# A change to a kernel

A Trainium2 kernel in raw Bass for eight cores. Each change is traced through the code before it is run; then its result is given, and at the end why.

## The inputs

From the reference program:

~~~python
kernel_name = 'mk_cond_seq_d2_seqx_r4_761d6d'
~~~

The reference program's inputs, by name, type and shape, before any split over the cores:

~~~text
x: float32 [8, 256, 512]
itok_B_17_1546: int32 [8]
itok_B_1_2: int32 [8]
_lenS: int32 [8]
L0_cond_Wq: float32 [512, 512]
L0_cond_Wk: float32 [512, 512]
L0_cond_Wv: float32 [512, 512]
L0_cond_Wp: float32 [512, 512]
L0_cond_bp: float32 [512]
L0_cond_cW1: float32 [512, 2048]
L0_cond_cb1: float32 [2048]
L0_cond_cW2: float32 [2048, 512]
L0_cond_cb2: float32 [512]
L0_cond_mW1: float32 [1024, 2048]
L0_cond_mb1: float32 [2048]
L0_cond_mW2: float32 [2048, 512]
L0_cond_mb2: float32 [512]
L1_cond_W_down: float32 [3, 512, 256]
L1_cond_b_down: float32 [3, 256]
L1_cond_W_up: float32 [3, 256, 512]
L1_cond_b_up: float32 [3, 512]
L1_cond_gamma: float32 [3, 512]
L1_cond_beta: float32 [3, 512]
~~~

## The kernel

This version passes the check below.

~~~python
import numpy as np
import concourse.bass as bass
import concourse.mybir as mybir
from contextlib import ExitStack
NCORES = 8
T, V, H, K, R = 256, 512, 2048, 256, 3
LN_EPS = 1e-5
SCORE_SCALE = float(V) ** -0.5
P = 128
VC, KC, QT = V // P, K // P, T // P
HC = H // P
UNIT = VC * V
PIECE = UNIT // 2
GRP = 2 * P
ATT_UNITS, CMS_UNITS, MOD_UNITS = 4, HC // 2, 3 * HC // 4
ADAPTER = ATT_UNITS + CMS_UNITS + MOD_UNITS
RAW_SLOTS, SPLIT_SLOTS = 6, 5
FINE = 3
EDGES = [[0, V // 2, V, 2 * V, 3 * V, 4 * V], [0, V, 2 * V, 3 * V, 4 * V], [0, V, 2 * V, 3 * V, 4 * V]]
LAG = 4
GRID, OFF = 512, 192
H_SLOTS = LAG + 2
LAST = 3
CB1, MB1, BP, CB2, MB2 = 0, HC, 2 * HC, 2 * HC + VC, 2 * HC + 2 * VC
COLS = 2 * HC + 3 * VC
DMA = 16
WARM_UP, REWARM = 24, 10
Q_BANK, K_BANK, S_BANK, V_BANK, PT_BANK = (0, 1, 2, 3), (4, 5, 6, 7), (0, 1), (2, 3), 4
O_BANK = HID_BANK = (5, 6, 7, 0)
ATT_BANK = SUM_BANK = (1, 2, 3, 4)
DOWN_BANK, Y_BANK = (5, 6), (7, 0)
def pieces_before(u):
    return sum(len(EDGES[n]) - 1 if n < FINE else 2 for n in range(u))
def build_program():
    F32, F32R, I32 = mybir.dt.float32, mybir.dt.float32r, mybir.dt.int32
    ALU, ACT, AX = mybir.AluOpType, mybir.ActivationFunctionType, mybir.AxisListType
    nc = bass.Bass("TRN2", target_bir_lowering=False)
    xT = nc.dram_tensor("xT", [VC, P, T], F32, kind="ExternalInput").ap()
    front = nc.dram_tensor("front_weights", [FINE, P * UNIT], F32, kind="ExternalInput").ap()
    weights = nc.dram_tensor("weights", [ADAPTER - FINE, P, UNIT], F32, kind="ExternalInput").ap()
    cols_in = nc.dram_tensor("bias_cols", [P, COLS], F32, kind="ExternalInput").ap()
    tags_in = nc.dram_tensor("code_role", [P, 2], I32, kind="ExternalInput").ap()
    adapters = nc.dram_tensor("adapters", [R * P, UNIT], F32, kind="ExternalInput").ap()
    downs = nc.dram_tensor("down_bias", [R * P, KC], F32, kind="ExternalInput").ap()
    norms = nc.dram_tensor("norm_rows", [R, 3 * V], F32, kind="ExternalInput").ap()
    out = nc.dram_tensor("out", [T, V], F32, kind="ExternalOutput").ap()
    out_v = out.rearrange("(q p) v -> q p v", p=P)
    top = [(nc.sbuf_base + 31) // 32 * 32]
    def sb(name, shape, dt, beside=None):
        if beside is not None:
            top[0] += (beside + OFF - top[0]) % GRID
        size = 4
        for n in shape[1:]:
            size *= n
        at = top[0]
        top[0] += (size + 31) // 32 * 32
        assert top[0] <= nc.sbuf_usable_end, (name, top[0])
        return nc.alloc_sbuf_tensor_at(name, shape, dt, offset=at)
    slots = top[0]
    raw = sb("raw", [P, RAW_SLOTS, UNIT], F32)
    w_hi = sb("w_hi", [P, SPLIT_SLOTS, UNIT], F32R)
    w_lo = sb("w_lo", [P, SPLIT_SLOTS, UNIT], F32R)
    x = sb("x", [P, VC, T], F32)
    AP_ = sb("attn_pair", [P, VC, 2, T], F32R, slots)
    cols = sb("cols", [P, COLS], F32)
    tags = sb("tags", [P, 2], I32)
    feature = sb("feature", [P, VC], I32)
    cms_b = sb("cms_bias", [P, VC], F32)
    lane = sb("lane", [P, 1], I32)
    row = sb("adapter_row", [P, 1], I32)
    role = sb("role", [P, 1], I32)
    ident = sb("ident", [P, P], F32)
    ident_r = sb("ident_r", [P, P], F32R)
    two_rows = sb("two_rows", [P, P], F32)
    two_rows_r = sb("two_rows_r", [P, P], F32R)
    nmax = sb("minus_max", [P, QT], F32)
    psums = sb("prob_sum", [P, QT], F32)
    rsum = sb("prob_scale", [P, QT], F32)
    bd = sb("b_down", [P, KC], F32)
    stats = sb("ln_stats", [P, QT, 6], F32)
    mv = sb("ln_mean_var", [P, QT, 2], F32)
    rstd = sb("ln_rstd", [P, QT], F32)
    half = sb("minus_half", [P, 1], F32)
    eps = sb("eps", [P, 1], F32)
    zeros = sb("zeros", [P, T], F32R)
    woken = sb("woken", [P, 1], F32)
    shared = top[0]
    XP = sb("x_pair", [P, VC, 2, T], F32R, slots)
    q_at = top[0]
    QP = sb("q_pair", [P, VC, 2, T], F32R)
    KP = sb("k_pair", [P, VC, 2, T], F32R, q_at)
    v_at = top[0]
    VP = sb("v_pair", [P, 2, QT, V], F32R)
    probs = sb("probs", [P, QT, T], F32)
    PT = sb("probsT_pair", [P, QT, 2, T], F32R, v_at)
    OP = sb("o_pair", [P, VC, 2, T], F32R, slots - OFF)
    top[0] = shared
    hid = sb("hidden", [P, 4, T], F32)
    HP = sb("hidden_pair", [P, H_SLOTS, 2, T], F32R, slots)
    cms = sb("cms", [P, VC, T], F32)
    CP = sb("cms_pair", [P, VC, 2, T], F32R, slots)
    rest = sb("x_plus_cms", [P, VC, T], F32)
    gam = sb("y_gamma", [P, QT, V], F32)
    res = sb("result", [P, QT, V], F32)
    z, ZP = cms, CP
    ahid = sb("adapter_hidden", [P, KC, T], F32)
    AH = sb("adapter_hidden_pair", [P, KC, 2, T], F32R)
    norm = sb("norm", [P, 3, V], F32)
    up = sb("b_up_pair", [P, V], F32R)
    with ExitStack() as es:
        bank = [es.enter_context(nc.psum_tensor(f"bank{i}", [P, V], F32)) for i in range(8)]
        def sem(name):
            return es.enter_context(nc.semaphore(name))
        def tokens(i):
            return bank[i][:, 0:T]
        x_in = [sem(f"x_in{k}") for k in range(VC)]
        fine_in = [[sem(f"unit{u}_in{j}") for j in range(len(EDGES[u]) - 1)] for u in range(FINE)]
        raw_in = [sem(f"raw_in{i}") for i in range(RAW_SLOTS)]
        cols_sem, tags_sem, down_in, norm_in = sem("cols_in"), sem("tags_in"), sem("down_in"), sem("norm_in")
        adapter_in = sem("adapter_in")
        x_hi = [sem(f"x_hi{k}") for k in range(VC)]
        x_lo, split_hi, split_lo = (sem(n) for n in ("x_lo", "split_hi", "split_lo"))
        const_made, rows_made, zeros_made, consts, row_made = sem("const_made"), sem("rows_made"), sem("zeros_made"), sem("consts"), sem("row_made")
        hot_done, cms_b_done = sem("hot_done"), sem("cms_b_done")
        q_done, q_hi, q_lo = sem("q_done"), sem("q_hi"), sem("q_lo")
        k_done, k_hi, k_lo = sem("k_done"), sem("k_hi"), sem("k_lo")
        v_done, v_hi, v_lo = sem("v_done"), sem("v_hi"), sem("v_lo")
        s_done, max_done, exp_done, rsum_done, probs_done = (
            sem(n) for n in ("s_done", "max_done", "exp_done", "rsum_done", "probs_done"))
        pt_done, pt_hi, pt_lo = sem("pt_done"), sem("pt_hi"), sem("pt_lo")
        o_done, o_hi, o_lo = sem("o_done"), sem("o_hi"), sem("o_lo")
        a_done, a_hi, a_lo = sem("a_done"), sem("a_hi"), sem("a_lo")
        l1_done, act_done, h_lo, l2_done = (sem(n) for n in ("l1_done", "act_done", "h_lo", "l2_done"))
        c_done, cms_done, c_hi, c_lo = (sem(n) for n in ("c_done", "cms_done", "c_hi", "c_lo"))
        rest_done, rest_b, m_done = sem("rest_done"), sem("rest_b"), sem("m_done")
        t_done, z_done, z_hi, z_lo = sem("t_done"), sem("z_done"), sem("z_hi"), sem("z_lo")
        up_hi, up_lo, dn_done, ah_hi, ah_done, ah_lo, y_done = (
            sem(n) for n in ("up_hi", "up_lo", "dn_done", "ah_hi", "ah_done", "ah_lo", "y_done"))
        st_done, mv_done, var_done, rstd_done, yg_done, res_done = (
            sem(n) for n in ("st_done", "mv_done", "var_done", "rstd_done", "yg_done", "res_done"))
        stored = sem("stored")
        block = es.enter_context(nc.Block())
        def second_done(s):
            if s % HC >= HC - LAST:
                return (c_done, VC) if s < HC else (m_done, VC)
            return l2_done, s + 1 - s // HC * LAST
        def freed(u):
            if u < ATT_UNITS:
                return ((q_done, VC), (k_done, VC), (v_done, QT), (a_done, VC))[u]
            if u < ATT_UNITS + CMS_UNITS:
                return second_done(2 * (u - ATT_UNITS) + 1)
            four, which = divmod(u - ATT_UNITS - CMS_UNITS, 3)
            return (l1_done, HC + 4 * four + 2 * which + 2) if which < 2 else second_done(HC + 4 * four + 3)
        def both(u):
            return [(u, 0), (u, 1)]
        with_chunk = {s: [(ATT_UNITS + 2 + s // 2, s % 2)] for s in range(LAG + 2, HC)}
        with_chunk.update({s: [(ATT_UNITS + 2 + (s + 1) // 2, (s + 1) % 2)] for s in range(LAG + 1)})
        with_chunk[LAG + 1] = []
        m0 = ATT_UNITS + CMS_UNITS
        turn = both(m0 + 2) + both(m0 + 3)
        with_chunk.update({HC: [(m0 + 4, 0)], HC + 1: [(m0 + 4, 1)], HC + 2: [(m0 + 5, 0)], HC + 3: [(m0 + 5, 1)],
                           HC + 4: [(m0 + 6, 0)], HC + 5: [(m0 + 6, 1)], HC + 6: [], HC + 7: both(m0 + 7),
                           HC + 8: both(m0 + 8), HC + 9: both(m0 + 9), HC + 10: [], HC + 11: both(m0 + 10),
                           HC + 12: both(m0 + 11), HC + 13: both(m0 + 12), HC + 14: [], HC + 15: []})
        V_HALVES = [slice(0, V // 2), slice(V // 2, V)]
        PARTS = [[(1, slice(0, V))], [(2, slice(0, V // 2)), (3, slice(V // 2, V))]]
        def span(u, j):
            at = slice(EDGES[u][j], EDGES[u][j + 1]) if u < FINE else slice(j * PIECE, (j + 1) * PIECE)
            return at, pieces_before(u) + j + 1
        def load_piece(queue, u, j):
            at, _ = span(u, j)
            piece = front[u, P * at.start:P * at.stop].rearrange("(p n) -> p n", p=P)
            queue.dma_start(raw[:, u, at], piece).then_inc(fine_in[u][j], DMA)
        @block.sync
        def _(sp):
            for k in range(VC):
                sp.dma_start(x[:, k, :], xT[k]).then_inc(x_in[k], DMA)
                if k + 2 < len(fine_in[0]):
                    load_piece(sp, 0, k + 2)
            for u in range(1, FINE):
                for j in range(len(fine_in[u])):
                    load_piece(sp, u, j)
            for u in range(FINE, ADAPTER):
                if u >= RAW_SLOTS:
                    sp.wait_ge(split_lo, pieces_before(u - RAW_SLOTS + 1))
                sp.dma_start(raw[:, u % RAW_SLOTS, :], weights[u - FINE]).then_inc(raw_in[u % RAW_SLOTS], DMA)
                if u == FINE:
                    sp.dma_start(cols[:, :], cols_in).then_inc(cols_sem, DMA)
                    sp.dma_start(tags[:, :], tags_in).then_inc(tags_sem, DMA)
            for q in range(QT):
                for n, at in PARTS[q]:
                    sp.wait_ge(res_done, n)
                    sp.dma_start(out_v[q, :, at], res[:, q, at]).then_inc(stored, DMA)
            sp.wait_ge(stored, PARTS[-1][-1][0] * DMA)
        @block.gpsimd
        def _(pool):
            nc.gpsimd.memset(ident[:, :], 0.0).then_inc(const_made, 1)
            nc.gpsimd.memset(two_rows[:, :], 0.0).then_inc(const_made, 1)
            pool.wait_ge(const_made, 2)
            nc.gpsimd.affine_select(out=ident[:, :], in_=ident[:, :], compare_op=ALU.not_equal, fill=1.0, base=0,
                                    pattern=[[-1, P]], channel_multiplier=1).then_inc(const_made, 1)
            nc.gpsimd.iota(feature[:, :], pattern=[[P, VC]], base=0, channel_multiplier=1).then_inc(const_made, 1)
            nc.gpsimd.iota(lane[:, :], pattern=[[0, 1]], base=0, channel_multiplier=1).then_inc(const_made, 1)
            nc.gpsimd.memset(half[:, :], -0.5).then_inc(const_made, 1)
            nc.gpsimd.memset(eps[:, :], LN_EPS).then_inc(const_made, 1)
            pool.wait_ge(row_made, 2)
            pool.wait_ge(split_lo, pieces_before(ADAPTER - RAW_SLOTS + 1))
            nc.gpsimd.indirect_dma_start(raw[:, ADAPTER % RAW_SLOTS, :], None, adapters,
                                         bass.IndirectOffsetOnAxis(row[:, 0:1], 0)).then_inc(adapter_in, DMA)
            nc.gpsimd.indirect_dma_start(bd[:, :], None, downs,
                                         bass.IndirectOffsetOnAxis(row[:, 0:1], 0)).then_inc(down_in, DMA)
            pool.wait_ge(l1_done, 1)
            nc.gpsimd.indirect_dma_start(norm[:, :, :].rearrange("p a v -> p (a v)"), None, norms,
                                         bass.IndirectOffsetOnAxis(role[:, 0:1], 0)).then_inc(norm_in, DMA)
            pool.wait_ge(cms_done, VC)
            for k in range(VC):
                pool.wait_ge(x_in[k], DMA)
            nc.gpsimd.tensor_tensor(rest[:, :, :], cms[:, :, :], x[:, :, :], ALU.add).then_inc(rest_done, 1)
            for q in range(QT):
                pool.wait_ge(mv_done, q + 1)
                nc.gpsimd.tensor_tensor(rstd[:, q:q + 1], mv[:, q, 1:2], eps[:, :], ALU.add).then_inc(var_done, 1)
                pool.wait_ge(var_done, q + 1)
                nc.gpsimd.tensor_tensor(rstd[:, q:q + 1], rstd[:, q:q + 1], half[:, :], ALU.pow).then_inc(rstd_done, 1)
        @block.scalar
        def _(act):
            def copy(dst, src, done, **more):
                nc.scalar.activation(dst, src, ACT.Copy, **more).then_inc(done, 1)
            def split(u, j):
                if u >= SPLIT_SLOTS and j == 0:
                    act.wait_ge(*freed(u - SPLIT_SLOTS))
                if u < FINE:
                    act.wait_ge(fine_in[u][j], DMA)
                elif u == ADAPTER:
                    act.wait_ge(adapter_in, DMA)
                else:
                    act.wait_ge(raw_in[u % RAW_SLOTS], (u // RAW_SLOTS + (u % RAW_SLOTS >= FINE)) * DMA)
                at, _ = span(u, j)
                copy(w_hi[:, u % SPLIT_SLOTS, at], raw[:, u % RAW_SLOTS, at], split_hi)
            load_piece(act, 0, 0)
            load_piece(act, 0, 1)
            act.wait_ge(zeros_made, 1)
            nc.scalar.activation(woken[:, :], zeros[:, 0:1].bitcast(F32), ACT.Copy)
            split(0, 0)
            split(0, 1)
            for k in range(1, VC):
                act.wait_ge(x_in[k], DMA)
                copy(XP[:, k, 0, :], x[:, k, :], x_hi[k])
                split(0, k + 1)
            for j in range(len(fine_in[1])):
                split(1, j)
            for f in range(VC):
                act.wait_ge(q_done, f + 1)
                copy(QP[:, f, 0, :], tokens(Q_BANK[f]), q_hi, scale=SCORE_SCALE)
            for f in range(VC):
                act.wait_ge(k_done, f + 1)
                copy(KP[:, f, 0, :], tokens(K_BANK[f]), k_hi)
                if f == 1:
                    split(2, 0)
            for j in range(1, VC):
                split(2, j)
            for q in range(QT):
                act.wait_ge(max_done, q + 1)
                nc.scalar.activation(probs[:, q, :], tokens(S_BANK[q]), ACT.Exp, bias=nmax[:, q:q + 1],
                                     accum_out=psums[:, q:q + 1]).then_inc(exp_done, 1)
            split(3, 0)
            split(3, 1)
            act.wait_ge(v_done, 1)
            copy(VP[:, 0, 0, :], bank[V_BANK[0]][:, :], v_hi)
            act.wait_ge(pt_done, 1)
            copy(PT[:, :, 0, :], bank[PT_BANK][:, :].rearrange("p (c t) -> p c t", c=QT), pt_hi)
            split(4, 0)
            act.wait_ge(v_done, 2)
            copy(VP[:, 0, 1, :], bank[V_BANK[1]][:, :], v_hi)
            for f in range(VC):
                act.wait_ge(o_done, f + 1)
                copy(OP[:, f, 0, :], tokens(O_BANK[f]), o_hi)
            split(4, 1)
            split(5, 0)
            act.wait_ge(cols_sem, DMA)
            for f in range(VC):
                act.wait_ge(a_done, f + 1)
                nc.scalar.activation(AP_[:, f, 0, :], tokens(ATT_BANK[f]), ACT.Identity,
                                     bias=cols[:, BP + f:BP + f + 1]).then_inc(a_hi, 1)
            split(5, 1)
            split(6, 0)
            def gelu(s):
                bias = cols[:, s:s + 1]
                src = tokens(HID_BANK[s % 4])
                act.wait_ge(l1_done, s + 1)
                if s >= H_SLOTS:
                    act.wait_ge(*second_done(s - H_SLOTS))
                if s >= 4:
                    act.wait_ge(h_lo, s - 3)
                nc.scalar.activation(HP[:, s % H_SLOTS, 0, :], src, ACT.Gelu, bias=bias)
                nc.scalar.activation(hid[:, s % 4, :], src, ACT.Gelu, bias=bias).then_inc(act_done, 1)
            for s in range(2 * HC):
                if s == HC:
                    for f in range(VC):
                        act.wait_ge(cms_done, f + 1)
                        copy(CP[:, f, 0, :], cms[:, f, :], c_hi)
                    for u, j in turn:
                        split(u, j)
                gelu(s)
                for u, j in with_chunk[s]:
                    split(u, j)
            act.wait_ge(norm_in, DMA)
            copy(up[:, :], norm[:, 2, :], up_hi)
            act.wait_ge(down_in, DMA)
            for f in range(VC):
                act.wait_ge(z_done, f + 1)
                copy(ZP[:, f, 0, :], z[:, f, :], z_hi)
            for c in range(KC):
                act.wait_ge(dn_done, c + 1)
                nc.scalar.activation(AH[:, c, 0, :], tokens(DOWN_BANK[c]), ACT.Gelu, bias=bd[:, c:c + 1]).then_inc(ah_hi, 1)
            for c in range(KC):
                nc.scalar.activation(ahid[:, c, :], tokens(DOWN_BANK[c]), ACT.Gelu, bias=bd[:, c:c + 1]).then_inc(ah_done, 1)
        @block.vector
        def _(dve):
            def lo(dst, src, part, done):
                nc.vector.tensor_tensor(dst, src, part.bitcast(F32), ALU.subtract).then_inc(done, 1)
            def split(u, j):
                at, n = span(u, j)
                dve.wait_ge(split_hi, n)
                lo(w_lo[:, u % SPLIT_SLOTS, at], raw[:, u % RAW_SLOTS, at], w_hi[:, u % SPLIT_SLOTS, at], split_lo)
            nc.vector.memset(zeros[:, :].bitcast(F32), 0.0).then_inc(zeros_made, 1)
            dve.wait_ge(const_made, 7)
            for at in (0, 32):
                nc.vector.memset(two_rows[at:at + 1, :], 1.0).then_inc(rows_made, 1)
            dve.wait_ge(rows_made, 2)
            nc.vector.tensor_copy(ident_r[:, :], ident[:, :]).then_inc(consts, 1)
            nc.vector.tensor_copy(two_rows_r[:, :], two_rows[:, :]).then_inc(consts, 1)
            dve.wait_ge(x_in[0], DMA)
            nc.vector.tensor_copy(XP[:, 0, 0, :], x[:, 0, :]).then_inc(x_hi[0], 1)
            for k in range(VC):
                dve.wait_ge(x_hi[k], 1)
                lo(XP[:, k, 1, :], x[:, k, :], XP[:, k, 0, :], x_lo)
                for j in ([0, 1] if k == 0 else [k + 1]):
                    split(0, j)
            for k in range(VC):
                split(1, k)
            for f in range(VC):
                dve.wait_ge(q_hi, f + 1)
                nc.vector.scalar_tensor_tensor(QP[:, f, 1, :], tokens(Q_BANK[f]), SCORE_SCALE, QP[:, f, 0, :].bitcast(F32),
                                               ALU.mult, ALU.subtract).then_inc(q_lo, 1)
            for f in range(VC):
                dve.wait_ge(k_hi, f + 1)
                lo(KP[:, f, 1, :], tokens(K_BANK[f]), KP[:, f, 0, :], k_lo)
                if f == 1:
                    split(2, 0)
            split(2, 1)
            for q in range(QT):
                dve.wait_ge(s_done, q + 1)
                nc.vector.tensor_reduce(nmax[:, q:q + 1], tokens(S_BANK[q]), AX.X, ALU.max, negate=True).then_inc(max_done, 1)
            split(2, 2)
            split(2, 3)
            for q in range(QT):
                dve.wait_ge(exp_done, q + 1)
                nc.vector.reciprocal(rsum[:, q:q + 1], psums[:, q:q + 1]).then_inc(rsum_done, 1)
                dve.wait_ge(rsum_done, q + 1)
                nc.vector.tensor_scalar(probs[:, q, :], probs[:, q, :], rsum[:, q:q + 1], None, ALU.mult).then_inc(probs_done, 1)
            split(3, 0)
            dve.wait_ge(v_hi, 1)
            lo(VP[:, 1, 0, :], bank[V_BANK[0]][:, :], VP[:, 0, 0, :], v_lo)
            dve.wait_ge(pt_hi, 1)
            lo(PT[:, :, 1, :], bank[PT_BANK][:, :].rearrange("p (c t) -> p c t", c=QT), PT[:, :, 0, :], pt_lo)
            split(3, 1)
            dve.wait_ge(v_hi, 2)
            for at in V_HALVES:
                lo(VP[:, 1, 1, at], bank[V_BANK[1]][:, at], VP[:, 0, 1, at], v_lo)
            split(4, 0)
            for f in range(VC):
                dve.wait_ge(o_hi, f + 1)
                lo(OP[:, f, 1, :], tokens(O_BANK[f]), OP[:, f, 0, :], o_lo)
            dve.wait_ge(tags_sem, DMA)
            nc.vector.scalar_tensor_tensor(row[:, :], tags[:, 1:2], float(P), lane[:, :], ALU.mult, ALU.add).then_inc(row_made, 1)
            nc.vector.tensor_copy(role[:, :], tags[:, 1:2]).then_inc(row_made, 1)
            dve.wait_ge(cols_sem, DMA)
            nc.vector.tensor_tensor(cms_b[:, :], feature[:, :], tags[:, 0:1].to_broadcast([P, VC]), ALU.is_equal).then_inc(hot_done, 1)
            dve.wait_ge(hot_done, 1)
            nc.vector.tensor_tensor(cms_b[:, :], cms_b[:, :], cols[:, CB2:CB2 + VC], ALU.add).then_inc(cms_b_done, 1)
            split(4, 1)
            split(5, 0)
            for f in range(VC):
                dve.wait_ge(a_hi, f + 1)
                nc.vector.scalar_tensor_tensor(AP_[:, f, 1, :], tokens(ATT_BANK[f]), cols[:, BP + f:BP + f + 1],
                                               AP_[:, f, 0, :].bitcast(F32), ALU.add, ALU.subtract).then_inc(a_lo, 1)
            split(5, 1)
            split(6, 0)
            def hidden_lo(s):
                dve.wait_ge(act_done, s + 1)
                lo(HP[:, s % H_SLOTS, 1, :], hid[:, s % 4, :], HP[:, s % H_SLOTS, 0, :], h_lo)
            def cms_out(f):
                dve.wait_ge(c_done, f + 1)
                nc.vector.tensor_scalar(cms[:, f, :], tokens(SUM_BANK[f]), cms_b[:, f:f + 1], None, ALU.add).then_inc(cms_done, 1)
            def cms_lo(f):
                dve.wait_ge(c_hi, f + 1)
                lo(CP[:, f, 1, :], cms[:, f, :], CP[:, f, 0, :], c_lo)
            dve.wait_ge(cms_b_done, 1)
            for s in range(2 * HC):
                if s == HC:
                    cms_out(0)
                    for f in range(1, VC):
                        cms_out(f)
                        cms_lo(f - 1)
                    cms_lo(VC - 1)
                    for u, j in turn:
                        split(u, j)
                hidden_lo(s)
                for u, j in with_chunk[s]:
                    split(u, j)
            dve.wait_ge(rest_done, 1)
            for f in range(VC):
                nc.vector.tensor_scalar(rest[:, f, :], rest[:, f, :], cols[:, MB2 + f:MB2 + f + 1], None, ALU.add).then_inc(rest_b, 1)
            dve.wait_ge(up_hi, 1)
            lo(up[32:64, :], norm[32:64, 2, :], up[32:64, :], up_lo)
            def z_(f):
                dve.wait_ge(m_done, f + 1)
                dve.wait_ge(rest_b, f + 1)
                nc.vector.tensor_tensor(z[:, f, :], tokens(SUM_BANK[f]), rest[:, f, :], ALU.add).then_inc(t_done, 1)
                dve.wait_ge(t_done, f + 1)
                nc.vector.tensor_scalar(z[:, f, :], z[:, f, :], 0.0, 1.0, ALU.max, ALU.min).then_inc(z_done, 1)
            def z_lo_(f):
                dve.wait_ge(z_hi, f + 1)
                lo(ZP[:, f, 1, :], z[:, f, :], ZP[:, f, 0, :], z_lo)
            z_(0)
            for f in range(1, VC):
                z_(f)
                z_lo_(f - 1)
            z_lo_(VC - 1)
            def adapter_lo(c):
                dve.wait_ge(ah_done, c + 1)
                lo(AH[:, c, 1, :], ahid[:, c, :], AH[:, c, 0, :], ah_lo)
            def norm_stats(q):
                dve.wait_ge(y_done, q + 1)
                nc.vector.bn_stats(stats[:, q, :], bank[Y_BANK[q]][:, :]).then_inc(st_done, 1)
            def norm_sums(q):
                dve.wait_ge(st_done, q + 1)
                nc.vector.bn_aggr(mv[:, q, :], stats[:, q, :]).then_inc(mv_done, 1)
            def norm_gamma(q):
                dve.wait_ge(mv_done, q + 1)
                for _, at in PARTS[q]:
                    nc.vector.scalar_tensor_tensor(gam[:, q, at], bank[Y_BANK[q]][:, at], mv[:, q, 0:1], norm[:, 0, at],
                                                   ALU.subtract, ALU.mult).then_inc(yg_done, 1)
            def norm_beta(q):
                dve.wait_ge(rstd_done, q + 1)
                for n, at in PARTS[q]:
                    dve.wait_ge(yg_done, n)
                    nc.vector.scalar_tensor_tensor(res[:, q, at], gam[:, q, at], rstd[:, q:q + 1], norm[:, 1, at],
                                                   ALU.mult, ALU.add).then_inc(res_done, 1)
            for c in range(KC):
                adapter_lo(c)
            norm_stats(0)
            norm_sums(0)
            norm_gamma(0)
            norm_stats(1)
            norm_sums(1)
            norm_beta(0)
            norm_gamma(1)
            norm_beta(1)
        @block.tensor
        def _(pe):
            mm = nc.tensor.matmul
            def product(dst, w, a, first, last):
                mm(dst, w[0], a[0], start=first, stop=False)
                mm(dst, w[0], a[1], start=False, stop=False)
                return mm(dst, w[1], a[0], start=False, stop=last)
            def weight(u, at, n):
                return w_hi[:, u % SPLIT_SLOTS, at:at + n], w_lo[:, u % SPLIT_SLOTS, at:at + n]
            def pair(t, k, at=0, n=T):
                return t[:, k, 0, at:at + n], t[:, k, 1, at:at + n]
            def ready(u, j):
                pe.wait_ge(split_lo, span(u, j)[1])
            pe.wait_ge(zeros_made, 1)
            def warm(count):
                for n in range(count):
                    mm(tokens(7), zeros[:, 0:P], zeros[:, :], start=True, stop=True)
            warm(WARM_UP)
            for k in range(VC):
                for i, (arrived, n) in enumerate(((x_hi[k], 1), (x_lo, k + 1))):
                    pe.wait_ge(arrived, n)
                    for f in range(VC):
                        if i == k == 0 and f == VC // 2:
                            warm(REWARM)
                        if i == 0 and (f == 0 or k == 0 and f == VC // 2):
                            pe.wait_ge(split_hi, span(0, 0 if k == f == 0 else k + 1)[1])
                        mm(tokens(Q_BANK[f]), weight(0, k * V + f * P, P)[0], pair(XP, k)[i], start=k == 0 and i == 0, stop=False)
                ready(0, k + 1)
                for f in range(VC):
                    m = mm(tokens(Q_BANK[f]), weight(0, k * V + f * P, P)[1], pair(XP, k)[0], start=False, stop=k == VC - 1)
                    if k == VC - 1:
                        m.then_inc(q_done, 1)
            def projected(u, banks, src, arrived, done):
                def part(f, k):
                    return product(tokens(banks[f]), weight(u, k * V + f * P, P), pair(src, k), k == 0, k == VC - 1)
                for k in range(VC // 2):
                    arrived(k)
                    for f in range(VC):
                        part(f, k)
                for f in range(VC):
                    for k in range(VC // 2, VC):
                        if f == 0:
                            arrived(k)
                        m = part(f, k)
                    m.then_inc(done, 1)
            projected(1, K_BANK, XP, lambda k: ready(1, k), k_done)
            pe.wait_ge(q_lo, VC)
            for f in range(VC):
                pe.wait_ge(k_lo, f + 1)
                for q in range(QT):
                    m = product(tokens(S_BANK[q]), pair(QP, f, q * P, P), pair(KP, f), f == 0, f == VC - 1)
                    if f == VC - 1:
                        m.then_inc(s_done, 1)
            def values(t, ks):
                for k in ks:
                    ready(2, k)
                    m = product(bank[V_BANK[t]][:, :], pair(XP, k, t * P, P), weight(2, k * V, V), k == 0, k == VC - 1)
                return m
            values(0, range(VC)).then_inc(v_done, 1)
            values(1, [0])
            pe.wait_ge(probs_done, QT)
            pe.wait_ge(consts, 2)
            for c in range(QT):
                for q in range(QT):
                    m = nc.tensor.transpose(bank[PT_BANK][:, c * T + q * P:c * T + (q + 1) * P], probs[:, q, c * P:(c + 1) * P], ident[:, :])
            m.then_inc(pt_done, 1)
            values(1, range(1, VC)).then_inc(v_done, 1)
            pe.wait_ge(pt_lo, 1)
            for c in range(QT):
                for f in range(VC):
                    if f == 0 or c == 1 and f == VC // 2:
                        pe.wait_ge(v_lo, c + 1 + (f > 0))
                    m = product(tokens(O_BANK[f]), (VP[:, 0, c, f * P:(f + 1) * P], VP[:, 1, c, f * P:(f + 1) * P]), pair(PT, c),
                                c == 0, c == QT - 1)
                    if c == QT - 1:
                        m.then_inc(o_done, 1)
            ready(3, 1)
            projected(3, ATT_BANK, OP, lambda k: pe.wait_ge(o_lo, k + 1), a_done)
            def layer1(s, ks, src, first, last):
                c = s % HC
                u = ATT_UNITS + c // 2 if s < HC else m0 + c // 4 * 3 + c // 2 % 2
                m = None
                for k in ks:
                    m = product(tokens(HID_BANK[s % 4]), weight(u, k * GRP + c % 2 * P, P), pair(src, k % VC),
                                first and k == ks[0], last and k == ks[-1])
                if last:
                    m.then_inc(l1_done, 1)
            def layer1_free(s):
                ready(ATT_UNITS + s // 2 if s < HC else m0 + s % HC // 4 * 3 + s // 2 % 2, 0)
                if s >= 4:
                    pe.wait_ge(act_done, s - 3)
            def second(s):
                c = s % HC
                return (ATT_UNITS + c // 2, PIECE + c % 2 * V) if s < HC else (m0 + c // 4 * 3 + 2, c % 4 * V)
            def layer2_part(s, f, last):
                u, at = second(s)
                return product(tokens(SUM_BANK[f]), weight(u, at + f * P, P), pair(HP, s % H_SLOTS), s % HC == 0, last)
            def layer2(s):
                ready(second(s)[0], 1)
                pe.wait_ge(h_lo, s + 1)
                for f in range(VC):
                    m = layer2_part(s, f, False)
                m.then_inc(l2_done, 1)
            def layer2_last(end, done):
                ready(second(end - 1)[0], 1)
                for f in range(VC):
                    for s in range(end - LAST, end):
                        if f == 0:
                            pe.wait_ge(h_lo, s + 1)
                        m = layer2_part(s, f, s == end - 1)
                    m.then_inc(done, 1)
            FIRST = range(VC)
            layer1_free(0)
            for k in FIRST:
                pe.wait_ge(a_lo, k + 1)
                for s in range(2):
                    layer1(s, [k], AP_, k == 0, k == VC - 1)
            for s in range(2, HC):
                layer1_free(s)
                layer1(s, FIRST, AP_, True, True)
                if s >= LAG:
                    layer2(s - LAG)
            for s in range(HC - LAG, HC - LAST):
                layer2(s)
            layer2_last(HC, c_done)
            for s in range(HC, HC + 4):
                layer1_free(s)
                layer1(s, FIRST, AP_, True, False)
            SECOND = range(VC, 2 * VC)
            ready(m0 + 1, 1)
            for k in SECOND:
                pe.wait_ge(c_lo, k - VC + 1)
                for s in range(HC, HC + 2):
                    layer1(s, [k], CP, False, k == 2 * VC - 1)
            for s in range(HC + 2, HC + 4):
                layer1(s, SECOND, CP, False, True)
            for s in range(HC + 4, 2 * HC):
                layer1_free(s)
                layer1(s, FIRST, AP_, True, False)
                ready(m0 + s % HC // 4 * 3 + s // 2 % 2, 1)
                layer1(s, SECOND, CP, False, True)
                layer2(s - LAG)
            for s in range(2 * HC - LAG, 2 * HC - LAST):
                layer2(s)
            layer2_last(2 * HC, m_done)
            pe.wait_ge(up_lo, 1)
            for q in range(QT):
                mm(bank[Y_BANK[q]][:, :], two_rows_r[:, :], up[:, :], start=True, stop=False)
            def turned(q, fs):
                for f in fs:
                    for i in range(2):
                        mm(bank[Y_BANK[q]][:, f * P:(f + 1) * P], ZP[:, f, 1 - i, q * P:(q + 1) * P], ident_r[:, :], start=False, stop=False)
            ready(ADAPTER, 1)
            for k in range(VC):
                pe.wait_ge(z_lo, k + 1)
                for c in range(KC):
                    m = product(tokens(DOWN_BANK[c]), weight(ADAPTER, k * K + c * P, P), pair(ZP, k), k == 0, k == VC - 1)
                    if k == VC - 1:
                        m.then_inc(dn_done, 1)
                if k == 1:
                    for q in range(QT):
                        turned(q, [0])
            def up_hi_part(q):
                for c in range(KC):
                    pe.wait_ge(ah_hi, c + 1)
                    for i in range(2):
                        mm(bank[Y_BANK[q]][:, :], AH[:, c, 0, q * P:(q + 1) * P], weight(ADAPTER, PIECE + c * V, V)[i],
                           start=False, stop=False)
            def up_lo_part(q):
                for c in range(KC):
                    pe.wait_ge(ah_lo, c + 1)
                    m = mm(bank[Y_BANK[q]][:, :], AH[:, c, 1, q * P:(q + 1) * P], weight(ADAPTER, PIECE + c * V, V)[0],
                           start=False, stop=c == KC - 1)
                m.then_inc(y_done, 1)
            turned(0, range(1, VC))
            up_hi_part(0)
            turned(1, range(1, VC))
            up_lo_part(0)
            up_hi_part(1)
            up_lo_part(1)
    return nc
def kernel(x, itok_B_17_1546, itok_B_1_2, _lenS, L0_cond_Wq, L0_cond_Wk, L0_cond_Wv, L0_cond_Wp, L0_cond_bp,
           L0_cond_cW1, L0_cond_cb1, L0_cond_cW2, L0_cond_cb2, L0_cond_mW1, L0_cond_mb1, L0_cond_mW2, L0_cond_mb2,
           L1_cond_W_down, L1_cond_b_down, L1_cond_W_up, L1_cond_b_up, L1_cond_gamma, L1_cond_beta):
    from concourse.bass_utils import run_bass_kernel_spmd
    def lanes(w):
        w = np.asarray(w)
        return w.reshape(-1, P, w.shape[-1]).transpose(1, 0, 2)
    def flat(*parts):
        return np.concatenate([p.reshape(P, -1) for p in parts], axis=1)
    cW1, cW2, mW1, mW2 = (lanes(w) for w in (L0_cond_cW1, L0_cond_cW2, L0_cond_mW1, L0_cond_mW2))
    units = [flat(lanes(w)) for w in (L0_cond_Wq, L0_cond_Wk, L0_cond_Wv, L0_cond_Wp)]
    for g in range(HC // 2):
        units.append(flat(cW1[:, :, g * GRP:(g + 1) * GRP], cW2[:, 2 * g:2 * g + 2]))
    for g in range(0, HC // 2, 2):
        units += [flat(mW1[:, :, i * GRP:(i + 1) * GRP]) for i in (g, g + 1)] + [flat(mW2[:, 2 * g:2 * g + 4])]
    weights = np.ascontiguousarray(np.stack(units[FINE:]))
    front = np.ascontiguousarray(np.stack(
        [np.concatenate([units[u][:, a:b].reshape(-1) for a, b in zip(EDGES[u], EDGES[u][1:])]) for u in range(FINE)]))
    cols = np.ascontiguousarray(np.concatenate(
        [np.asarray(b).reshape(-1, P).T for b in (L0_cond_cb1, L0_cond_mb1, L0_cond_bp, L0_cond_cb2, L0_cond_mb2)], axis=1))
    W_down, W_up, b_down = (np.asarray(a) for a in (L1_cond_W_down, L1_cond_W_up, L1_cond_b_down))
    adapters = np.ascontiguousarray(np.concatenate([flat(lanes(W_down[r]), lanes(W_up[r])) for r in range(R)]))
    downs = np.ascontiguousarray(b_down.reshape(R, KC, P).transpose(0, 2, 1).reshape(R * P, KC))
    norms = np.ascontiguousarray(np.concatenate([np.asarray(a) for a in (L1_cond_gamma, L1_cond_beta, L1_cond_b_up)], axis=1))
    codes, roles, x = np.asarray(itok_B_17_1546), np.asarray(itok_B_1_2), np.asarray(x)
    in_maps = []
    for b in range(NCORES):
        tags = np.ascontiguousarray(np.repeat(np.stack([codes[b], roles[b]])[None, :], P, axis=0))
        in_maps.append({"xT": np.ascontiguousarray(x[b].T.reshape(VC, P, T)), "front_weights": front, "weights": weights,
                        "bias_cols": cols, "code_role": tags,
                        "adapters": adapters, "down_bias": downs, "norm_rows": norms})
    r = run_bass_kernel_spmd(build_program(), in_maps, core_ids=list(range(NCORES)))
    return np.stack([r.results[b]["out"] for b in range(NCORES)])
~~~

## The check

Each version is built for the chip and then run in the instruction-level simulator with its race detector on. The run must end, and the outputs must be finite and agree with the reference within bounds. A version can fail by a data race, a semaphore race, a deadlock, NaN or inf, wrong values, a read of memory that it has not written, or a refusal by the build. The simulator fills memory that was never written with NaN and refuses most reads of bytes that still belong to an earlier tile.

## Change 1, to the kernel above

~~~diff
--- before.py
+++ after.py
@@ -93,7 +93,7 @@
     VP = sb("v_pair", [P, 2, QT, V], F32R)
     probs = sb("probs", [P, QT, T], F32)
     PT = sb("probsT_pair", [P, QT, 2, T], F32R, v_at)
-    OP = sb("o_pair", [P, VC, 2, T], F32R, slots - OFF)
+    OP = [sb(f"o_pair{h}", [P, VC // 2, 2, T], F32R, at) for h, at in enumerate((slots - OFF, slots))]
     top[0] = shared
     hid = sb("hidden", [P, 4, T], F32)
     HP = sb("hidden_pair", [P, H_SLOTS, 2, T], F32R, slots)
@@ -270,10 +270,11 @@
             copy(PT[:, :, 0, :], bank[PT_BANK][:, :].rearrange("p (c t) -> p c t", c=QT), pt_hi)
             split(4, 0)
             act.wait_ge(v_done, 2)
-            copy(VP[:, 0, 1, :], bank[V_BANK[1]][:, :], v_hi)
+            for at in V_HALVES:
+                copy(VP[:, 0, 1, at], bank[V_BANK[1]][:, at], v_hi)
             for f in range(VC):
                 act.wait_ge(o_done, f + 1)
-                copy(OP[:, f, 0, :], tokens(O_BANK[f]), o_hi)
+                copy(OP[f // 2][:, f % 2, 0, :], tokens(O_BANK[f]), o_hi)
             split(4, 1)
             split(5, 0)
             act.wait_ge(cols_sem, DMA)
@@ -364,13 +365,13 @@
             dve.wait_ge(pt_hi, 1)
             lo(PT[:, :, 1, :], bank[PT_BANK][:, :].rearrange("p (c t) -> p c t", c=QT), PT[:, :, 0, :], pt_lo)
             split(3, 1)
-            dve.wait_ge(v_hi, 2)
-            for at in V_HALVES:
+            for h, at in enumerate(V_HALVES):
+                dve.wait_ge(v_hi, h + 2)
                 lo(VP[:, 1, 1, at], bank[V_BANK[1]][:, at], VP[:, 0, 1, at], v_lo)
+            for f in range(VC):
+                dve.wait_ge(o_hi, f + 1)
+                lo(OP[f // 2][:, f % 2, 1, :], tokens(O_BANK[f]), OP[f // 2][:, f % 2, 0, :], o_lo)
             split(4, 0)
-            for f in range(VC):
-                dve.wait_ge(o_hi, f + 1)
-                lo(OP[:, f, 1, :], tokens(O_BANK[f]), OP[:, f, 0, :], o_lo)
             dve.wait_ge(tags_sem, DMA)
             nc.vector.scalar_tensor_tensor(row[:, :], tags[:, 1:2], float(P), lane[:, :], ALU.mult, ALU.add).then_inc(row_made, 1)
             nc.vector.tensor_copy(role[:, :], tags[:, 1:2]).then_inc(row_made, 1)
@@ -491,7 +492,7 @@
                         m.then_inc(q_done, 1)
             def projected(u, banks, src, arrived, done):
                 def part(f, k):
-                    return product(tokens(banks[f]), weight(u, k * V + f * P, P), pair(src, k), k == 0, k == VC - 1)
+                    return product(tokens(banks[f]), weight(u, k * V + f * P, P), src(k), k == 0, k == VC - 1)
                 for k in range(VC // 2):
                     arrived(k)
                     for f in range(VC):
@@ -502,7 +503,7 @@
                             arrived(k)
                         m = part(f, k)
                     m.then_inc(done, 1)
-            projected(1, K_BANK, XP, lambda k: ready(1, k), k_done)
+            projected(1, K_BANK, lambda k: pair(XP, k), lambda k: ready(1, k), k_done)
             pe.wait_ge(q_lo, VC)
             for f in range(VC):
                 pe.wait_ge(k_lo, f + 1)
@@ -534,7 +535,7 @@
                     if c == QT - 1:
                         m.then_inc(o_done, 1)
             ready(3, 1)
-            projected(3, ATT_BANK, OP, lambda k: pe.wait_ge(o_lo, k + 1), a_done)
+            projected(3, ATT_BANK, lambda k: pair(OP[k // 2], k % 2), lambda k: pe.wait_ge(o_lo, k + 1), a_done)
             def layer1(s, ks, src, first, last):
                 c = s % HC
                 u = ATT_UNITS + c // 2 if s < HC else m0 + c // 4 * 3 + c // 2 % 2
~~~

### Trace

1. Hunks in order.
   - Allocation: `OP` becomes two tensors `o_pair0` and `o_pair1`, [128, 2, 2, 256] F32R, beside `slots - OFF` and `slots`.
   - ACT: the copy of `V_BANK[1]` (bank 3) into `VP[:, 0, 1, :]` becomes two copies over `V_HALVES`, each incrementing `v_hi`. `OP` is indexed `OP[f // 2][:, f % 2, ...]`.
   - DVE: the wait `v_hi >= 2` becomes `h + 2` inside the half loop, and the `OP` low loop moves before `split(4, 0)`.
   - PE: `projected` takes a function `src(k)`. Both calls are adapted.

2. Allocation. Each half is 2*2*256*4 = 4096 bytes. `top[0] += (beside + OFF - top[0]) % GRID` puts `o_pair0` at slots mod 512 and `o_pair1` at slots+192 mod 512. Since 4096 is a multiple of 512, `o_pair1` starts exactly 192 bytes after `o_pair0` ends. Names are distinct. Phase one after `shared` is XP, QP, KP, VP (8192 each), probs 2048, PT 4096 and OP 8192, that is 47104 plus pads. The overlay after `top[0] = shared` is 4096+12288+4096+8192+4096*3+2048+4096+6144+2048 = 55296 plus pads, which is larger. The peak is therefore not set by OP.

3. Does the 192-byte shift put `o_pair1` under something written too early? OP ends near 47104+192+pads from `shared`, and the overlay has `res`, `ahid`, `AH` and the start of `norm` there. The earliest writer is the DMA into `norm`, after `pool.wait_ge(l1_done, 1)`. The first `l1_done` is issued on PE after `projected(3, ...)`, and matmuls complete in program order, so all OP reads are over. The ACT writes and the DVE reads and writes of OP are behind `o_lo`, which PE waited for. The overlap is harmless.

4. Indices of OP. f=0 gives OP[0][:,0], f=1 OP[0][:,1], f=2 OP[1][:,0], f=3 OP[1][:,1]. PE reads `pair(OP[k // 2], k % 2)` after `o_lo >= k+1`, giving the same map. For XP, `lambda k: pair(XP, k)` yields the former operand. Shapes are [128, 256] in every case, and every half has both its hi and lo written first.

5. Counts of `v_hi`. ACT increments once for V0, then at columns 0:256 (value 2) and 256:512 (value 3). DVE waits 1, then h=0: 2, h=1: 3. `v_lo` reaches 1, 2, 3. PE waits `c + 1 + (f > 0)`: c=0,f=0 gives 1; c=1,f=0 gives 2; c=1,f=2 gives 3. At c=1, f=0 and 1 read columns 0:256, covered by the first half; f=2 and 3 read the second. All increments of `v_hi` come from ACT in queue order, so the SBUF data of each half is ordered and the thresholds are unambiguous.

6. Does the reordering on DVE close a cycle? DVE now waits `o_hi` before `split(4, 0)`. ACT reaches `o_hi` after its own `split(4, 0)`, which waits only on `raw_in[4]`. The unit-4 DMA waits for nothing, since 4 < `RAW_SLOTS`. `o_done` on PE needs `pt_lo` and `v_lo` 3, all issued by DVE before the moved loop. `ready(3, 1)` needs the piece finished at `split(3, 1)`, also earlier. The SP queue needs `split_lo` of unit 4 only for unit 10. The order of `split_lo` increments is unchanged: (3,1), (4,0), (4,1). No cycle appears.

7. What about PSUM bank 3 around the split copy? ACT issues
   `copy(VP[:, 0, 1, at], bank[V_BANK[1]][:, at], v_hi)` for 0:256, then for 256:512. When the first completes, `v_hi` is 2. DVE passes `dve.wait_ge(v_hi, 2)` and issues `lo(VP[:, 1, 1, at], bank[V_BANK[1]][:, at], ...)`, which reads bank 3 columns 0:256. ACT's next instruction reads bank 3 columns 256:512, both over all 128 partitions. `bank3` is [128, 512] fp32, 2048 bytes: exactly one bank, so the two halves share it.

8. Does any wait separate these two reads? ACT waits for nothing from DVE between the two halves; its next wait is `act.wait_ge(o_done, f + 1)`. DVE's wait for 3 comes only after its first-half subtraction has been issued. The subtraction of half 0 and the copy of half 1 are thus unordered, and if DVE is waiting at that point the second copy follows immediately. The Trainium skill, in "PSUM — Partial Sum Buffer", says that ScalarE and VectorE touching the same bank and quadrant at once collide even when both only read and even at disjoint columns; the hardware neither arbitrates nor stalls. Before the change, value 2 meant the whole ACT copy had finished, so both DVE halves came after it.

9. Could timing hide it? DVE must issue `split(3, 1)` before the wait. If that runs late, ACT may already be done. The event is therefore schedule-dependent, but no printed line orders it; any check of ordering sees an unordered pair on one bank.

10. Other bank pairs near the change. In the O stage, ACT reads `O_BANK[f]`, then DVE reads it after `o_hi >= f+1`, while ACT moves on to another of 5, 6, 7, 0. PE's c=1 group for f+1 writes a different bank from the one ACT or DVE holds. Projection 3 writes bank 1 first (`ATT_BANK`), then 2, 3, 4; bank 3 was last read by DVE before `v_lo` 3, which PE already waited for. `PT` from bank 4 is serialised by `pt_hi`. None of these collides.

11. Weighing. Allocation, indexing, semaphore counts and the moved DVE loop all hold. The single fault is in step 8: ACT's copy of the second half of bank 3 against DVE's subtraction from the first half, ordered by nothing. The forecast is a data race in the form of a PSUM bank conflict. Remaining doubt lies in whether the checker reports two reads of disjoint columns.

Verdict before the run: it fails with a data race (chance of passing: 20 in 100).

### Result

The version failed with a data race.

~~~text
PsumBankConflict: PSUM bank conflict (core 0): DVE READ(bank3) and the earlier Activation READ(bank3) both use PSUM bank 3, partitions 0-31, and nothing orders them: the earlier instruction is Activation instruction #36 and engine DVE is only synchronized with Activation instructions through #35.
Prior Instruction I-260 : ACT Activation out=[dt.float32r@v_pair_73_set+768:[[2048, 128], [1, 256]]] in=[dt.float32@bank3_set+256:[[512, 128], [1, 256]], 0, 1, 0] func=ActivationFunctionType.Copy  update:S[v_hi]++1
Current Instruction I-637 : DVE TensorTensor out=[dt.float32r@v_pair_73_set+1536:[[2048, 128], [1, 256]]] in=[dt.float32@bank3_set:[[512, 128], [1, 256]], dt.float32@v_pair_73_set+512:[[2048, 128], [1, 256]]] op=AluOpType.subtract  update:S[v_lo]++1
~~~

## Trying a fix

Step 8 found this fault. In the message, Activation #36 (I-260) is the second-half copy, reading bank3 at +256, and DVE's I-637 is the first-half subtraction, synchronized only through #35, the first-half copy. A repair can order that pair; an ACT wait for `v_lo` 2 does so while keeping both halves staged.

~~~diff
--- before.py
+++ after.py
@@ -271,5 +271,7 @@
             split(4, 0)
             act.wait_ge(v_done, 2)
-            for at in V_HALVES:
+            for h, at in enumerate(V_HALVES):
+                if h:
+                    act.wait_ge(v_lo, 2)
                 copy(VP[:, 0, 1, at], bank[V_BANK[1]][:, at], v_hi)
             for f in range(VC):
~~~

`v_lo` reaches 2 when the first-half subtraction completes, so ACT reads the second half only afterwards, and `v_hi` 3 then admits DVE's second half. The new wait could close a cycle, but DVE needs only `v_hi` 2, `pt_hi` and `split(3, 1)`, all issued earlier on ACT. The increment to 3 follows the wait. Counts and addresses are unchanged. The main doubt is a second fault hidden behind this one, in the moved `OP` loop or its halves; none was found. Chance of passing: 93 in 100.

The patched version passed the check.

The run confirms that an ACT wait for `v_lo` 2 removes the conflict without a deadlock; the patched version was not run on a chip. This cures the fault and keeps both split loops. It gives up the overlap of ACT's second copy with DVE's first subtraction. The forecast's "DVE needs only" is too narrow: DVE's queue also waits, among others, for `exp_done`, issued earlier on ACT, and for `s_done` from PE, which needs nothing that ACT issues after the new wait, so no cycle closes.

## Why change 1 failed

The deciding rule comes from the Trainium skill, "PSUM — Partial Sum Buffer", and the check applies it to accesses that nothing orders: two engines on one bank and quadrant at the same time conflict, reads included, at any columns. Before the change, one full copy preceded `v_hi` 2, so DVE's wait kept both its halves behind ACT's read.

A chip can be harmed: the skill page says overlapping readers raise `PSUM_COLLISION` and mostly get wrong data. Whether the two reads overlap here depends on timing (not run).

The trace in hindsight. The forecast was right. Step 8 decided it, after step 7 had named the exact pair. Recounts agree: 47104 and 55296 bytes, `v_hi` at 2 and 3, `v_lo` at 1, 2 and 3. The result settles the doubt in step 11, since the checker does report two reads of disjoint columns. The patched version keeps the split `OP`, the moved `o_lo` loop and both halves of the copy, so the check raised no objection to what steps 3, 4, 5 and 6 closed.

To carry over. When a PSUM evacuation is split into halves with a semaphore count for each, check whether the consumer on the other engine can start on the first half while the producer still reads the second half of the same bank; disjoint columns do not separate them.
